# A change to a kernel

A Trainium2 kernel in raw Bass. Each change is traced through the code before it is run; then its result is given, and at the end why.

## The inputs

From the reference program:

~~~python
kernel_name = 'mk_macaron_d2_jaxref_r8_f7df9a'
~~~

The reference program's inputs, by name, type and shape:

~~~text
L0_attn_x: float32 [2, 1024, 256]
L0_attn_ln1_g: float32 [256]
L0_attn_ln1_b: float32 [256]
L0_attn_ln2_g: float32 [256]
L0_attn_ln2_b: float32 [256]
L0_attn_tm_decay: float32 [256]
L0_attn_tm_first: float32 [256]
L0_attn_tm_mk: float32 [1, 1, 256]
L0_attn_tm_mv: float32 [1, 1, 256]
L0_attn_tm_mr: float32 [1, 1, 256]
L0_attn_Wk: float32 [256, 256]
L0_attn_Wv: float32 [256, 256]
L0_attn_Wr: float32 [256, 256]
L0_attn_Wo: float32 [256, 256]
L0_attn_cm_mk: float32 [1, 1, 256]
L0_attn_cm_mr: float32 [1, 1, 256]
L0_attn_Wkey: float32 [1024, 256]
L0_attn_Wval: float32 [256, 1024]
L0_attn_Wcr: float32 [256, 256]
L0_ffn_gate_w: float32 [256, 8]
L0_ffn_w_gate: float32 [8, 256, 176]
L0_ffn_w_up: float32 [8, 256, 176]
L0_ffn_w_down: float32 [8, 176, 256]
L0_ffn_sw_gate: float32 [256, 352]
L0_ffn_sw_up: float32 [256, 352]
L0_ffn_sw_down: float32 [352, 256]
L1_attn_W_in: float32 [768, 256]
L1_attn_b_in: float32 [768]
L1_attn_W_out: float32 [256, 256]
L1_attn_b_out: float32 [256]
L1_ffn_gate_w: float32 [256, 32]
L1_ffn_wg: float32 [32, 256, 96]
L1_ffn_wu: float32 [32, 256, 96]
L1_ffn_wd: float32 [32, 96, 256]
L1_ffn_sg: float32 [256, 192]
L1_ffn_su: float32 [256, 192]
L1_ffn_sd: float32 [192, 256]
~~~

## The kernel

This version passes the check below. Parts that the changes do not touch are left out, as marked.

~~~python
from contextlib import ExitStack
import concourse.bass as bass
from concourse import mybir
F32 = mybir.dt.float32
F32R = mybir.dt.float32r
ACT = mybir.ActivationFunctionType
ALU = mybir.AluOpType
AX = mybir.AxisListType
P = 128
D = 256
KD = D // P
BATCH, SEQ = 2, 1024
NTOK = BATCH * SEQ
BT = 512
NB = NTOK // BT
QB = SEQ // BT
NT = BT // P
# ... lines 18 to 20 left out
SLOT = 2 * CW
# ... lines 22 to 25 left out
        self.routed = width // self.per
        self.shared = -(-shared // P)
        self.C = self.routed + self.shared
        self.slot = [(first_slot + c) % nslots for c in range(self.C)]
NSLOTS = 26
L0 = Ffn(8, 2, 176, 352, 0, NSLOTS)
L1 = Ffn(32, 6, 96, 192, L0.C, NSLOTS)
assert L1.C == NSLOTS
A0_PIECES = 13
A0_HID = 8
A1_PIECES = 5
A0_AT = L0.C * SLOT
# ... lines 38 to 42 left out
assert A0_AT + A0_PIECES * 2 * PW <= A0_SCRATCH and A1_PIECES * 2 * PW <= 4 * SLOT
VEC = ["ln1_g", "ln1_b", "ln2_g", "ln2_b", "tm_first", "tm_mk", "tm_mv", "tm_mr", "cm_mk", "cm_mr", "b_out"]
VCOL = {n: KD * i for i, n in enumerate(VEC)}
BIN = KD * len(VEC)
# ... lines 47 to 53 stand in the diff
    place = [32 * -(-nc.sbuf_base // 32)]
    def sb(name, shape, dt, at=None):
        size = 4
        for n in shape[1:]:
            size *= n
        if at is None:
            at = place[0]
            place[0] += 32 * -(-size // 32)
        return nc.alloc_sbuf_tensor_at(name, shape, dt, offset=at)
    with ExitStack() as ctx:
        def sem(name):
            return ctx.enter_context(nc.semaphore(name))
        wbyte = place[0]
        W = sb("W", [P, NSLOTS * SLOT], F32R)
# ... lines 68 to 76 stand in the diff
        stage_at = place[0]
        stage = sb("stage", [P, 3 * CW], F32)
        ident = sb("ident", [P, P], F32)
        ones = sb("ones", [P, P], F32R)
        vec = sb("vec", [P, NV], F32)
# ... lines 82 to 88 stand in the diff
        Acol = sb("Acol", [P, KD], F32)
        assert place[0] <= nc.sbuf_usable_end
        at0, at1 = wbyte + 4 * A0_SCRATCH, wbyte + 4 * A1_SCRATCH
        x_raw = sb("x_raw", [P, NTOK // P, D], F32, at0)
        XA = sb("XA", [P, KD, BT], F32, at0)
        Hb = sb("Hb", [P, KD, BT + 2], F32, at0 + 4096)
        OP = sb("OP", [P, 2, KD, BT], F32R, at0 + 4096 + 4 * KD * (BT + 2) + 16)
        M = sb("M", [P, KD, BT], F32, stage_at)
        Dl = sb("Dl", [P, KD, BT], F32, stage_at + 4096)
        QQ = sb("QQ", [P, QB, KD, BT], F32, at1)
        XR = sb("XR", [P, QB, KD, BT], F32, at1 + 8192)
        CS = sb("CS", [P, 2, BT], F32, at1 + 16384)
        KK = sb("KK", [P, KD, BT], F32, at1 + 20480)
        ps = ctx.enter_context(nc.psum_tensor("ps", [P, 8, BT], F32))
        YB, GB, AUX = 0, 2, 6
# ... lines 104 to 106 left out
        def piece_w(at, i, part, a):
            a = at + i * 2 * PW + part * PW + a
            return W[:, a:a + P]
        def col(name, k):
            return vec[:, VCOL[name] + k:VCOL[name] + k + 1]
# ... lines 112 to 115 left out
        def xn(b, part):
            return XN[:, bass.ds((b % 2) * 2 + part, 1)].rearrange("p a k t -> p (a k) t")
        def both(row):
            return row.unsqueeze(1).broadcast_to([P, KD, BT])
# ... lines 120 to 124 left out
        w_ready = sem("w_ready")
        x_turned = sem("x_turned")
        x_ready = sem("x_ready")
        cs_landed = sem("cs_landed")
        out_turned = sem("out_turned")
        out_copied = sem("out_copied")
# ... lines 131 to 145 left out
        lni = Ln("lni")
        class FfnSems:
            def __init__(self, name):
                self.gu = sem(name + "_gu")
                self.silu = sem(name + "_silu")
                self.prod = sem(name + "_prod")
                self.gated = sem(name + "_gated")
                self.hi = sem(name + "_hi")
                self.lo = sem(name + "_lo")
                self.down = sem(name + "_down")
# ... lines 156 to 160 left out
                self.turned = sem(name + "_turned")
                self.cb = sem(name + "_cb")
        class Attn0Sems:
            def __init__(self, name):
                self.v = sem(name + "_v")
                self.mixed = sem(name + "_mixed")
# ... lines 167 to 172 stand in the diff
                self.sr = sem(name + "_sr")
        class Attn1Sems:
            def __init__(self, name):
                self.v = sem(name + "_v")
# ... lines 177 to 180 left out
                self.ksum = sem(name + "_ksum")
                self.kstat = sem(name + "_kstat")
# ... lines 183 to 186 left out
                self.mixed = sem(name + "_mixed")
                self.mix_hi = sem(name + "_mix_hi")
                self.mix_lo = sem(name + "_mix_lo")
# ... lines 190 to 195 left out
        piece_of = {}
        def piece(key, src, start, n, free=None):
# ... lines 198 to 245 left out
        def _(pool):
            for i, (src, start, n, free) in enumerate(pieces):
# ... lines 248 to 251 left out
                nc.gpsimd.tensor_scalar(W[:, start:start + n], stage[:, a:a + n], 1.0, 0.0, ALU.mult, ALU.add).then_inc(hi_split, 1)
                pool.wait_ge(hi_split, i + 1)
                nc.gpsimd.tensor_tensor(W[:, start + n:start + 2 * n], stage[:, a:a + n],
                                        W[:, start:start + n].bitcast(F32), ALU.subtract).then_inc(w_ready, 1)
        @block.tensor
        def _(pe):
            mm = nc.tensor.matmul
            def product(dst, terms):
                passes = [(l[0], r[0]) for l, r in terms] + [(l[1], r[0]) for l, r in terms] + [(l[0], r[1]) for l, r in terms]
                for n, (l, r) in enumerate(passes):
                    last = mm(dst, l, r, start=(n == 0), stop=(n == len(passes) - 1))
# ... lines 263 to 270 stand in the diff
                    for k in range(KD):
                        last = mm(ps[:, AUX, t:t + 1], Tm[:, k, t * P:(t + 1) * P], ones[:, 0:1].bitcast(F32), start=(k == 0), stop=(k == KD - 1))
                last.then_inc(L.stat, 1)
            def ln_spread(L, r):
                pe.wait_ge(L.diag, r + 1)
                mm(ps[:, AUX + 1, :], ones[:, :].bitcast(F32), Tm[:, 0, :], start=True, stop=True).then_inc(L.stat, 1)
            pe.wait_ge(x_landed, 16)
            pe.wait_ge(consts_in, 64)
            for b in range(NB):
                if b >= 2:
                    pe.wait_ge(x_ready, b - 1)
                for k in range(KD):
                    for t in range(NT):
                        last = nc.tensor.transpose(ps[:, GB + 2 * (b % 2) + k, t * P:(t + 1) * P],
                                                   x_raw[:, b * NT + t, k * P:(k + 1) * P], ident[:, :])
                last.then_inc(x_turned, 1)
# ... lines 287 to 290 left out
            pe.wait_ge(x_ready, NB)
            def up(f, fs, w_of, n, i, r):
# ... lines 293 to 297 left out
                for u, what in enumerate(("gate", "up")):
                    last = product(ps[:, GB + 2 * (i % 2) + u, :],
# ... lines 300 to 302 left out
            def head(f, fs, w_of, gw, n, r):
                pe.wait_ge(lnj.xn, r + 1)
                for t in range(NT):
                    for k in range(KD):
                        last = mm(ps[:, AUX + 1, t * f.E:(t + 1) * f.E], Cn[:, k, t * P:(t + 1) * P], gw[:, k, :],
                                  start=(k == 0), stop=(k == KD - 1))
                last.then_inc(fs.logits, 1)
                up(f, fs, w_of, n, 0, r)
            def slot(f, fs, w_of, n, t, r, xr, after, attention=None, final=None):
                C = f.C
                def down(i):
                    c = w_of[1][i]
                    pe.wait_ge(fs.lo, t + i + 1)
                    for part_w, part_h in ((0, 0), (1, 0), (0, 1)):
                        for m in range(KD):
                            last = mm(ps[:, YB + m, :], chunk_w(f, c, "down", part_w, m), HL[:, part_h, i % 2, :],
                                      start=(i == 0 and part_w == part_h), stop=(i == C - 1 and part_h == 1))
                    last.then_inc(fs.down, 1)
                for i in range(1, C):
                    up(f, fs, w_of, n, i, r)
                    if i == 2:
                        pe.wait_ge(fs.rep, n + 1)
                        for tile in range(NT):
# ... lines 326 to 334 stand in the diff
                        pe.wait_ge(fs.cb, n + 1)
                        ln_mean(lnj, r + 1)
                    elif i == 7:
# ... lines 338 to 349 stand in the diff
                    down(C - 1)
                if final:
                    pe.wait_ge(x_ready, xr + 1)
                    for tile in range(NT):
                        for k in range(KD):
                            a = (tile % 2) * D + k * P
                            last = nc.tensor.transpose(ps[:, YB + tile // 2, a:a + P], Tm[:, k, tile * P:(tile + 1) * P], ident[:, :])
# ... lines 357 to 375 stand in the diff
                    for part_w, part_h in ((0, 0), (1, 0), (0, 1)):
                        for m in range(KD):
                            last = mm(ps[:, YB + m, :], piece_w(A0_AT, 5 + h, part_w, D + m * P), HL[:, part_h, h % 2, :],
# ... lines 379 to 415 stand in the diff
                            if h >= 2:
                                down(h - 2)
                        down(A0_HID - 2)
                        after()
                        down(A0_HID - 1)
                return do
            def attn1(ph):
                with pe.Fori(0, BATCH) as s:
                    for q in range(QB):
                        b = s * QB + q
                        r = JOBS + NB + b
                        if q == 0:
                            pe.wait_ge(w_ready, piece_of[("a1", A1_PIECES - 1)] + 1)
                        pe.wait_ge(lnj.xn, r + 1)
                        op = [(XN[:, 2 * (q % 2), k, :], XN[:, 2 * (q % 2) + 1, k, :]) for k in range(KD)]
                        for m, bank in enumerate((2, 3, 4, 5, 0, 1, 2, 3)):
                            if m == 0 and q == 0:
                                pe.wait_ge(x_ready, 5 * NB + b)
                            if m == 0 and q == 1:
                                pe.wait_ge(ph.q, b)
                                pe.wait_ge(ph.q2, b)
                            if m == 6:
                                pe.wait_ge(ph.rot, b + 1)
                            product(ps[:, bank, :],
# ... lines 440 to 447 stand in the diff
                    for q in range(QB):
                        b = s * QB + q
                        pe.wait_ge(ph.mix_lo, b + 1)
                        if q == 1:
                            pe.wait_ge(x_ready, 5 * NB + b)
                        for m in range(KD):
                            last = product(ps[:, YB + m, :],
                                           [((piece_w(A1_AT, 4, 0, k * D + m * P), piece_w(A1_AT, 4, 1, k * D + m * P)),
                                             (HL[:, 0, k, :], HL[:, 1, k, :])) for k in range(KD)])
                        last.then_inc(ph.y, 1)
# ... lines 458 to 460 left out
            with pe.Fori(1, NB + 1) as n:
                t, xr = L0.C + (n - 1) * B_ITEMS, NB + 2 * n - 1
# ... lines 463 to 479 left out
        def _(act):
            fn = nc.scalar.activation
            def ln_sq(L, r):
                act.wait_ge(L.centred, r + 1)
                fn(Tm[:, :, :], Cn[:, :, :], ACT.Square).then_inc(L.sq, 1)
            def ln_std(L, r):
                act.wait_ge(L.stat, 3 * r + 2)
# ... lines 487 to 492 stand in the diff
            ln_sq(lnj, 0)
            ln_std(lnj, 0)
            ln_xh(0, 0)
            def copy_out(b):
                act.wait_ge(out_turned, b + 1)
                act.wait_ge(out_free, b + 1)
                fn(stage[:, 0:NT * D], ps[:, YB:YB + 2, :], ACT.Copy).then_inc(out_copied, 1)
            def slot(f, fs, n, t, r, attention=None, final=False):
                C = f.C
                scores = Cn[:, 1, 0:NT * (f.E + 8)].rearrange("p (t e) -> p t e", t=NT)
                if f is L0:
                    act.wait_ge(fs.zed, n + 1)
                    fn(scores[:, :, 0:f.E], scores[:, :, 0:f.E], ACT.Exp).then_inc(fs.score, 1)
                else:
                    act.wait_ge(fs.logits, n + 1)
                    fn(scores[:, :, 0:f.E], ps[:, AUX + 1, 0:NT * f.E].rearrange("p (t e) -> p t e", t=NT),
                       ACT.Sigmoid).then_inc(fs.score, 1)
# ... lines 510 to 518 stand in the diff
                        ln_sq(lnj, r + 1)
                    elif i == 7:
# ... lines 521 to 588 stand in the diff
                    for q in range(QB):
                        b = s * QB + q
                        r = JOBS + NB + b
                        act.wait_ge(ph.kvq, 8 * b + 3)
                        act.wait_ge(ph.v, b * A1_STEPS + 1)
                        fn(KK[:, 1, :], ps[:, 4, :], ACT.Identity, bias=bcol(2)).then_inc(ph.k2, 1)
# ... lines 595 to 597 left out
                        fn(Tm[:, 1, :], KK[:, 1, :], ACT.Square).then_inc(ph.ksq, 1)
                        act.wait_ge(ph.kstat, b + 1)
                        fn(Tm[:, 0, :], ps[:, AUX, :], ACT.Sqrt, scale=float(D)).then_inc(ph.knorm, 1)
                        act.wait_ge(ph.kvq, 8 * b + 8)
                        fn(QQ[:, q, 1, :], ps[:, 3, :], ACT.Identity, bias=bcol(7)).then_inc(ph.q2, 1)
# ... lines 603 to 605 left out
                    for q in range(QB):
                        b = s * QB + q
                        act.wait_ge(ph.mixed, b + 1)
                        fn(HL[:, 0, :, :], KK[:, :, :], ACT.Copy).then_inc(ph.mix_hi, 1)
# ... lines 610 to 615 left out
            act.wait_ge(F0.lo, LAST0 + L0.C)
# ... lines 617 to 623 left out
        def _(dve):
            tt, ts, stt, copy = nc.vector.tensor_tensor, nc.vector.tensor_scalar, nc.vector.scalar_tensor_tensor, nc.vector.tensor_copy
            class Steps:
                def __init__(self, s, base):
                    self.s, self.base, self.n = s, base, 0
                def do(self, ins):
                    self.n += 1
                    ins.then_inc(self.s, 1)
                def sync(self):
                    dve.wait_ge(self.s, self.base + self.n)
            def ln_sum(L, r, src):
# ... lines 635 to 643 stand in the diff
            def ln_diag(L, r):
                st = Steps(L.v, LN_STEPS * r)
                st.n = 2
                dve.wait_ge(L.std, r + 1)
                st.do(nc.vector.reciprocal(rsd[:, 1, :], rsd[:, 0, :]))
                st.sync()
                stt(Tm[:, 0, :].rearrange("p (t j) -> p t j", t=NT), ident[:, :].unsqueeze(1).broadcast_to([P, NT, P]), float(D),
                    rsd[:, 1, :].unsqueeze(2).broadcast_to([P, NT, P]), ALU.mult, ALU.mult).then_inc(L.diag, 1)
            def ln_norm(L, r, dst):
                dve.wait_ge(L.stat, 3 * r + 3)
                tt(dst, Cn[:, :, :], both(ps[:, AUX + 1, :]), ALU.mult).then_inc(L.xnf, 1)
            def ln_xl(r, par):
                dve.wait_ge(lnj.xh, r + 1)
                tt(xn(par, 1), Cn[:, :, :], xn(par, 0).bitcast(F32), ALU.subtract).then_inc(lnj.xn, 1)
# ... lines 658 to 660 left out
            nc.vector.memset(ones[:, :].bitcast(F32), 1.0 / D).then_inc(consts_ready, 1)
# ... lines 662 to 671 left out
            def route(ph, f, b):
# ... lines 673 to 683 left out
                if f is L0:
                    st.do(nc.vector.tensor_reduce(s, logits, AX.X, ALU.max))
                    st.sync()
                    tt(scores[:, :, 0:E], logits, over(s), ALU.subtract).then_inc(ph.zed, 1)
                    dve.wait_ge(ph.score, b + 1)
                    st.do(nc.vector.tensor_reduce(s, scores[:, :, 0:E], AX.X, ALU.add))
                    st.sync()
                    st.do(nc.vector.reciprocal(c, s))
                    st.sync()
                    st.do(tt(scores[:, :, 0:E], scores[:, :, 0:E], over(c), ALU.mult))
# ... lines 694 to 700 stand in the diff
                st.sync()
                if f is L1:
                    st.do(nc.vector.tensor_reduce(s, top8[:, :, 0:K], AX.X, ALU.add))
                    st.sync()
                    st.do(nc.vector.tensor_scalar(s, s, 1e-20, None, ALU.add))
                    st.sync()
# ... lines 707 to 713 stand in the diff
                st.sync()
                st.do(tt(rest[:, :, 0:E], scores[:, :, 0:E], rest[:, :, 0:E], ALU.subtract))
                st.sync()
                if f is L1:
                    st.do(tt(rest[:, :, 0:E], rest[:, :, 0:E], over(c), ALU.mult))
                    st.sync()
                copy(rep, rest[:, :, 0:E].unsqueeze(3).broadcast_to([P, NT, E, f.per])).then_inc(ph.rep, 1)
                assert st.n == (ROUTE0 if f is L0 else ROUTE1), st.n
            def slot(f, fs, n, t, r, xr, attention=None, final=False):
                C = f.C
                here, nxt = xblock(n % NB), xblock((n + 1) % NB)
# ... lines 725 to 737 stand in the diff
                        dve.wait_ge(x_ready, xr)
                        ln_sum(lnj, r + 1, nxt)
                    elif i == 5:
                        ln_centre(lnj, r + 1, nxt)
                    elif i == 7:
                        ln_diag(lnj, r + 1)
                    elif i == 9:
# ... lines 745 to 757 stand in the diff
                src, nxt = xblock(b), xblock((n + 1) % NB)
                prev, cur = Hb[:, :, 0:BT], Hb[:, :, 1:BT + 1]
# ... lines 760 to 766 stand in the diff
                    st.sync()
                    st.do(tt(Dl[:, :, :], cur, prev, ALU.subtract))
                    st.do(copy(column(b % 2 + 1, which), Hb[:, :, BT:BT + 1]))
                    st.sync()
                def mix(name):
# ... lines 772 to 854 stand in the diff
                        st.sync()
                        st.do(tt(Dl[:, :, :], Dl[:, :, :], XA[:, :, :], ALU.add))
                        st.sync()
                        tt(src, src, Dl[:, :, :], ALU.add).then_inc(x_ready, 1)
                        assert st.n == A0_STEPS, st.n
                return do
            def attn1(ph):
                with dve.Fori(0, BATCH) as s:
                    for q in range(QB):
# ... lines 864 to 866 left out
                        dve.wait_ge(lnj.xn, r + 1)
                        st.do(copy(XR[:, q], Cn[:, :, :]))
                        dve.wait_ge(cs_landed, 16 * (b + 1))
                        def rotate(dst, m, bank_a, bank_b):
# ... lines 871 to 873 left out
                            return tt(dst, Tm[:, 0, :], Tm[:, 1, :], ALU.add)
                        dve.wait_ge(ph.kvq, 8 * b + 2)
                        rotate(KK[:, 0, :], 0, 2, 3).then_inc(ph.rot, 1)
# ... lines 877 to 885 stand in the diff
                        dve.wait_ge(ph.knorm, b + 1)
                        st.do(ts(Tm[:, 0, :], Tm[:, 0, :], 1e-12, None, ALU.max))
                        st.sync()
                        st.do(nc.vector.reciprocal(Tm[:, 0, :], Tm[:, 0, :]))
# ... lines 890 to 898 left out
                        tt(QQ[:, q, 0, :], Tm[:, 0, :], Tm[:, 1, :], ALU.add).then_inc(ph.q, 1)
                        nxt = xblock((b + 1) % NB)
                        dve.wait_ge(x_ready, 5 * NB + s * QB)
# ... lines 902 to 908 left out
                    for q in range(QB):
# ... lines 910 to 914 left out
                        for k in range(KD):
                            last = ts(KK[:, k, :], QQ[:, q, k, :], Acol[:, k:k + 1], None, ALU.mult)
# ... lines 917 to 927 left out
            with dve.Fori(1, NB + 1) as n:
                t, xr = L0.C + (n - 1) * B_ITEMS, NB + 2 * n - 1
# ... lines 930 to 937 left out
def chunks(gate, up, down, per):
    import numpy as np
    E, _, H = gate.shape
    C = H // per
# ... lines 942 to 958 left out
def kernel(**inputs):
# ... lines 960 to 971 left out
    rows = {"Q1": np.arange(P), "RQ": pair, "Q2": P + np.arange(P), "K1": D + np.arange(P), "RK": D + pair,
# ... lines 973 to 980 left out
    half = D // 2
# ... lines 982 to 998 left out
~~~

## The check

Each version is built for the chip and then run in the instruction-level simulator with its race detector on. The run must end, and the outputs must be finite and agree with the reference within bounds. A version can fail by a data race, a semaphore race, a deadlock, NaN or inf, wrong values, a read of memory that it has not written, or a refusal by the build. The simulator fills memory that was never written with NaN and refuses most reads of bytes that still belong to an earlier tile.

## Change 1, to the kernel above

~~~diff
--- before.py
+++ after.py
@@ -47,7 +47,7 @@
 NV = BIN + 8
 ROUTE0, ROUTE1 = 9, 9
 LN_STEPS = 3
-A0_STEPS, A1_STEPS = 17, 13
+A0_STEPS, A1_STEPS = 21, 13
 JOBS = 2 * NB
 B_ITEMS = L0.C + A0_HID
 def program(nc, x_in, w0, w1, wa0, wa1, gate0, gate1, vecs, cs, ident_in, out):
@@ -68,9 +68,11 @@
         X = sb("X", [P, NB, KD, BT], F32)
         XN = sb("XN", [P, 4, KD, BT], F32R)
         Cn = sb("Cn", [P, KD, BT], F32)
+        tm_at = place[0]
         Tm = sb("Tm", [P, KD, BT], F32)
-        R = sb("R", [P, 2, BT], F32R)
-        S = sb("S", [P, BT], F32)
+        sum_hi = sb("sum_hi", [P, BT], F32R)
+        sum_lo = sb("sum_lo", [P, BT], F32R, tm_at + 4 * BT)
+        S = sb("S", [P, 2, BT], F32)
         HL = sb("HL", [P, 2, 2, BT], F32R)
         rsd = sb("rsd", [P, 2, NT], F32)
         CB = sb("CB", [P, BT], F32)
@@ -82,7 +84,7 @@
         g0 = sb("g0", [P, KD, L0.E], F32)
         g1 = sb("g1", [P, KD, L1.E], F32)
         epsv = sb("epsv", [P, 1], F32)
-        idle = sb("idle", [P, 1], F32)
+        idle = sb("idle", [P, 2], F32)
         small = sb("small", [P, 2, NT], F32)
         halo = sb("halo", [P, 3, 2, KD], F32)
         apart = sb("apart", [P, QB, KD], F32)
@@ -167,6 +169,9 @@
                 self.mix_hi = sem(name + "_mix_hi")
                 self.mix_lo = sem(name + "_mix_lo")
                 self.proj = sem(name + "_proj")
+                self.v2 = sem(name + "_v2")
+                self.std2 = sem(name + "_std2")
+                self.ww = sem(name + "_ww")
                 self.arg = sem(name + "_arg")
                 self.e2 = sem(name + "_e2")
                 self.sig = sem(name + "_sig")
@@ -263,8 +268,8 @@
                 return last
             def ln_mean(L, r):
                 pe.wait_ge(L.sum_ready, r + 1)
-                mm(ps[:, AUX + 1, :], ones[:, :], R[:, 0, :], start=True, stop=False)
-                mm(ps[:, AUX + 1, :], ones[:, :], R[:, 1, :], start=False, stop=True).then_inc(L.stat, 1)
+                mm(ps[:, AUX + 1, :], ones[:, :], sum_hi[:, :], start=True, stop=False)
+                mm(ps[:, AUX + 1, :], ones[:, :], sum_lo[:, :], start=False, stop=True).then_inc(L.stat, 1)
             def ln_squares(L, r):
                 pe.wait_ge(L.sq, r + 1)
                 for t in range(NT):
@@ -326,9 +331,6 @@
                             last = nc.tensor.transpose(ps[:, AUX, tile * P:(tile + 1) * P],
                                                        Cn[:, 0, tile * P:(tile + 1) * P], ident[:, :])
                         last.then_inc(fs.turned, 1)
-                        pe.wait_ge(x_ready, xr)
-                        if final:
-                            pe.wait_ge(out_copied, n - NB + 1)
                     if attention:
                         attention(i)
                     elif i == 5:
@@ -338,12 +340,18 @@
                         ln_squares(lnj, r + 1)
                     elif i == 9:
                         ln_spread(lnj, r + 1)
-                    if i >= 2:
-                        down(i - 2)
+                    if i == 3:
+                        pe.wait_ge(x_ready, xr)
+                        if final:
+                            pe.wait_ge(out_copied, n - NB + 1)
+                    if i >= 3:
+                        down(i - 3)
+                down(C - 3)
                 down(C - 2)
                 if attention:
+                    attention("ahead of the last product")
                     down(C - 1)
-                    attention(C)
+                    attention("channel mixing")
                 else:
                     if after:
                         after()
@@ -357,19 +365,21 @@
                     last.then_inc(out_turned, 1)
             def attn0(ph, fs, n, t, r, xr, after):
                 b = n - 1
-                op = [(OP[:, 0, k, :], OP[:, 1, k, :]) for k in range(KD)]
-                def project(i):
+                mixed0 = [(OP[:, 0, k, :], OP[:, 1, k, :]) for k in range(KD)]
+                other = r + 1
+                mixed1 = [(xn(other, 0)[:, k], xn(other, 1)[:, k]) for k in range(KD)]
+                def project(piece, i, op):
                     pe.wait_ge(ph.mix_lo, b * 6 + i + 1)
                     for m in range(KD):
                         a = lambda k: k * D + m * P
-                        last = product(ps[:, AUX + m, :], [((piece_w(A0_AT, i, 0, a(k)), piece_w(A0_AT, i, 1, a(k))), op[k])
-                                                           for k in range(KD)])
+                        last = product(ps[:, AUX + m, :],
+                                       [((piece_w(A0_AT, piece, 0, a(k)), piece_w(A0_AT, piece, 1, a(k))), op[k]) for k in range(KD)])
                     last.then_inc(ph.proj, 1)
                 def hidden(h):
                     if h >= 2:
                         pe.wait_ge(fs.lo, t + L0.C + h - 1)
                     product(ps[:, GB + 2 * (h % 2), :],
-                            [((piece_w(A0_AT, 5 + h, 0, k * P), piece_w(A0_AT, 5 + h, 1, k * P)), op[k])
+                            [((piece_w(A0_AT, 5 + h, 0, k * P), piece_w(A0_AT, 5 + h, 1, k * P)), mixed0[k])
                              for k in range(KD)]).then_inc(fs.gu, 1)
                 def down(h):
                     pe.wait_ge(fs.lo, t + L0.C + h + 1)
@@ -379,37 +389,42 @@
                                       start=(h == 0 and part_w == part_h), stop=(h == A0_HID - 1 and part_h == 1))
                     last.then_inc(fs.down, 1)
                 def do(i):
-                    if i == 1:
-                        pe.wait_ge(w_ready, piece_of[("a0", A0_PIECES - 1)] + 1)
                     if i == 2:
-                        ln_mean(lni, 3 * b)
+                        ln_mean(lni, 2 * b)
                     if i == 3:
                         pe.wait_ge(fs.cb, n + 1)
-                        ln_squares(lni, 3 * b)
-                    if i == 4:
-                        ln_spread(lni, 3 * b)
+                        ln_squares(lni, 2 * b)
                     if i == 5:
-                        ln_mean(lni, 3 * b + 1)
-                    if i == 6:
-                        ln_squares(lni, 3 * b + 1)
-                    if i == 7:
-                        ln_spread(lni, 3 * b + 1)
-                    if 9 <= i <= 12:
-                        project(i - 9)
+                        pe.wait_ge(lni.diag, 2 * b + 1)
+                        mm(ps[:, AUX, :], ones[:, :].bitcast(F32), Tm[:, 0, :], start=True, stop=True)
+                        mm(ps[:, AUX + 1, :], ones[:, :].bitcast(F32), Tm[:, 1, :], start=True, stop=True).then_inc(lni.stat, 1)
+                    if i == 8:
+                        pe.wait_ge(w_ready, piece_of[("a0", A0_PIECES - 1)] + 1)
+                        project(0, 0, mixed0)
+                    if i == 9:
+                        pe.wait_ge(ph.ww, b + 1)
+                        project(2, 1, mixed1)
+                    if i == 10:
+                        pe.wait_ge(ph.sig, b + 1)
+                        project(1, 2, mixed0)
+                    if i == 12:
+                        project(3, 3, mixed1)
                     if i == 13:
-                        ln_mean(lni, 3 * b + 2)
-                    if i == L0.C:
-                        ln_squares(lni, 3 * b + 2)
-                        ln_spread(lni, 3 * b + 2)
-                        project(4)
-                        pe.wait_ge(ph.mix_lo, b * 6 + 6)
+                        ln_mean(lni, 2 * b + 1)
+                    if i == "ahead of the last product":
+                        ln_squares(lni, 2 * b + 1)
+                    if i == "channel mixing":
+                        ln_spread(lni, 2 * b + 1)
+                        pe.wait_ge(ph.mix_lo, b * 6 + 5)
                         for h in range(A0_HID):
                             hidden(h)
                             if h == 2:
+                                project(4, 5, mixed1)
+                                pe.wait_ge(x_ready, xr + 1)
+                            if h == 3:
                                 pe.wait_ge(ph.sr, b + 1)
                                 ln_mean(lnj, r + 1)
-                                pe.wait_ge(x_ready, xr + 1)
-                            if h == 4:
+                            if h == 5:
                                 ln_squares(lnj, r + 1)
                             if h == 6:
                                 ln_spread(lnj, r + 1)
@@ -440,8 +455,8 @@
                                     [((piece_w(A1_AT, m // 2, 0, k * D + (m % 2) * P), piece_w(A1_AT, m // 2, 1, k * D + (m % 2) * P)), op[k])
                                      for k in range(KD)]).then_inc(ph.kvq, 1)
                         pe.wait_ge(ph.ksum, b + 1)
-                        mm(ps[:, AUX, :], ones[:, :], R[:, 0, :], start=True, stop=False)
-                        mm(ps[:, AUX, :], ones[:, :], R[:, 1, :], start=False, stop=True).then_inc(ph.kstat, 1)
+                        mm(ps[:, AUX, :], ones[:, :], sum_hi[:, :], start=True, stop=False)
+                        mm(ps[:, AUX, :], ones[:, :], sum_lo[:, :], start=False, stop=True).then_inc(ph.kstat, 1)
                         ln_mean(lnj, r + 1)
                         ln_squares(lnj, r + 1)
                         ln_spread(lnj, r + 1)
@@ -487,6 +502,7 @@
                 fn(rsd[:, 0, :], ps[:, AUX, 0:NT], ACT.Sqrt, bias=epsv[:, :]).then_inc(L.std, 1)
             def ln_xh(r, par):
                 act.wait_ge(lnj.xnf, r + 1)
+                fn(idle[:, 1:2], epsv[:, :], ACT.Copy)
                 fn(xn(par, 0), Cn[:, :, :], ACT.Copy).then_inc(lnj.xh, 1)
             act.sem_inc(out_copied, 1)
             act.wait_ge(consts_ready, 1)
@@ -510,9 +526,18 @@
                 def turned():
                     act.wait_ge(fs.turned, n + 1)
                     fn(CB[:, :], ps[:, AUX, :], ACT.Copy).then_inc(fs.cb, 1)
+                def lead_hidden(i):
+                    if i < f.shared:
+                        act.wait_ge(fs.prod, n * C + i + 1)
+                    else:
+                        act.wait_ge(fs.gated, n * f.routed + i - f.shared + 1)
+                    hidden_hi(fs, t + i, i % 2)
                 for i in range(C):
-                    item(fs, t + i, i % 2, ready=(fs.prod, n * C + i + 1) if i < f.shared else
-                         (fs.gated, n * f.routed + i - f.shared + 1), between=turned if i == 2 else None)
+                    silu(fs, t + i, i % 2)
+                    if i == 2:
+                        turned()
+                    if i > 0:
+                        lead_hidden(i - 1)
                     if attention:
                         attention(i)
                     elif i == 5:
@@ -521,68 +546,72 @@
                         ln_std(lnj, r + 1)
                     elif i == 10:
                         ln_xh(r + 1, r + 1)
+                lead_hidden(C - 1)
                 if attention:
                     attention(C)
                 if final:
                     copy_out(n - NB)
-            def item(fs, t, half, ready, between=None):
+            def silu(fs, t, half):
                 act.wait_ge(fs.gu, t + 1)
-                if not isinstance(t, int) or t > 0:
-                    act.wait_ge(fs.lo, t)
-                fn(S[:, :], ps[:, GB + 2 * half, :], ACT.Silu).then_inc(fs.silu, 1)
-                if between:
-                    between()
-                act.wait_ge(*ready)
+                if not isinstance(t, int) or t > 1:
+                    act.wait_ge(fs.lo, t - 1)
+                fn(S[:, half, :], ps[:, GB + 2 * half, :], ACT.Silu).then_inc(fs.silu, 1)
+            def hidden_hi(fs, t, half):
                 if not isinstance(t, int) or t > 1:
                     act.wait_ge(fs.down, t - 1)
-                fn(HL[:, 0, half, :], S[:, :], ACT.Copy).then_inc(fs.hi, 1)
+                fn(HL[:, 0, half, :], S[:, half, :], ACT.Copy).then_inc(fs.hi, 1)
             def attn0(ph, fs, n, t, r):
                 b = n - 1
-                def lead(i):
+                def lead(i, buf):
                     act.wait_ge(ph.mixed, b * 6 + i + 1)
-                    if i > 0:
-                        act.wait_ge(ph.proj, b * 5 + i)
-                    fn(OP[:, 0], M[:, :, :], ACT.Copy).then_inc(ph.mix_hi, 1)
+                    if buf:
+                        fn(idle[:, 1:2], epsv[:, :], ACT.Copy)
+                    fn(OP[:, 0] if buf == 0 else xn(r + 1, 0), M[:, :, :], ACT.Copy).then_inc(ph.mix_hi, 1)
                 def do(i):
                     if i == 2:
-                        ln_sq(lni, 3 * b)
+                        ln_sq(lni, 2 * b)
                     if i == 3:
-                        ln_std(lni, 3 * b)
-                    if i == 5:
-                        ln_sq(lni, 3 * b + 1)
+                        ln_std(lni, 2 * b)
+                        act.wait_ge(ph.v2, b + 1)
+                        fn(small[:, 1, :], small[:, 0, :], ACT.Sqrt, bias=epsv[:, :]).then_inc(ph.std2, 1)
                     if i == 6:
-                        ln_std(lni, 3 * b + 1)
+                        lead(0, 0)
+                    if i == 7:
+                        lead(1, 1)
                     if i == 8:
-                        lead(0)
+                        act.wait_ge(ph.proj, b * 5 + 1)
+                        for k in range(KD):
+                            last = fn(Cn[:, k, :], ps[:, AUX + k, :], ACT.Identity, bias=col("tm_first", k))
+                        last.then_inc(ph.ww, 1)
+                        lead(2, 0)
                     if i == 9:
+                        act.wait_ge(ph.proj, b * 5 + 2)
+                        fn(Dl[:, :, :], ps[:, AUX:AUX + 2, :], ACT.Sigmoid).then_inc(ph.sig, 1)
                         act.wait_ge(ph.arg, b + 1)
                         fn(Tm[:, :, :], Cn[:, :, :], ACT.Exp)
                         fn(Cn[:, :, :], Cn[:, :, :], ACT.Exp, scale=-1.0).then_inc(ph.e2, 1)
-                        lead(1)
                     if i == 10:
-                        lead(2)
-                    if i == 11:
-                        act.wait_ge(ph.proj, b * 5 + 3)
-                        act.wait_ge(ph.mix_lo, b * 6 + 3)
-                        fn(M[:, :, :], ps[:, AUX:AUX + 2, :], ACT.Sigmoid).then_inc(ph.sig, 1)
-                        lead(3)
+                        lead(3, 1)
                     if i == 13:
-                        ln_sq(lni, 3 * b + 2)
+                        ln_sq(lni, 2 * b + 1)
                     if i == L0.C:
-                        ln_std(lni, 3 * b + 2)
-                        lead(4)
-                        act.wait_ge(ph.proj, b * 5 + 5)
-                        act.wait_ge(ph.mixed, b * 6 + 6)
-                        fn(Dl[:, :, :], ps[:, AUX:AUX + 2, :], ACT.Sigmoid).then_inc(ph.sr, 1)
-                        lead(5)
+                        ln_std(lni, 2 * b + 1)
+                        lead(4, 0)
+                        lead(5, 1)
                         for h in range(A0_HID):
-                            item(fs, t + L0.C + h, h % 2, (fs.silu, t + L0.C + h + 1))
+                            silu(fs, t + L0.C + h, h % 2)
+                            if h > 0:
+                                hidden_hi(fs, t + L0.C + h - 1, (h - 1) % 2)
                             if h == 2:
+                                act.wait_ge(ph.proj, b * 5 + 5)
+                                fn(Dl[:, :, :], ps[:, AUX:AUX + 2, :], ACT.Sigmoid).then_inc(ph.sr, 1)
+                            if h == 3:
                                 ln_sq(lnj, r + 1)
-                            if h == 4:
+                            if h == 5:
                                 ln_std(lnj, r + 1)
                             if h == 6:
                                 ln_xh(r + 1, r + 1)
+                        hidden_hi(fs, t + L0.C + A0_HID - 1, 1)
                 return do
             def attn1(ph):
                 with act.Fori(0, BATCH) as s:
@@ -635,9 +664,9 @@
                 st = Steps(L.v, LN_STEPS * r)
                 st.do(tt(Tm[:, 0, :], src[:, 0], src[:, 1], ALU.add))
                 st.sync()
-                st.do(copy(R[:, 0, :], Tm[:, 0, :]))
+                st.do(copy(sum_hi[:, :], Tm[:, 0, :]))
                 st.sync()
-                tt(R[:, 1, :], Tm[:, 0, :], R[:, 0, :].bitcast(F32), ALU.subtract).then_inc(L.sum_ready, 1)
+                tt(sum_lo[:, :], Tm[:, 0, :], sum_hi[:, :].bitcast(F32), ALU.subtract).then_inc(L.sum_ready, 1)
             def ln_centre(L, r, src):
                 dve.wait_ge(L.stat, 3 * r + 1)
                 tt(Cn[:, :, :], src, both(ps[:, AUX + 1, :]), ALU.subtract).then_inc(L.centred, 1)
@@ -694,7 +723,7 @@
                 else:
                     dve.wait_ge(ph.score, b + 1)
                 st.sync()
-                nc.vector.memset(idle[:, :], 0.0)
+                nc.vector.memset(idle[:, 0:1], 0.0)
                 for t in range(NT):
                     last = nc.vector.max(top8[:, t, :], scores[:, t, :])
                 st.do(last)
@@ -707,7 +736,7 @@
                     st.do(nc.vector.reciprocal(c, s))
                 st.do(nc.vector.memset(top8[:, :, K:8], -1.0))
                 st.sync()
-                nc.vector.memset(idle[:, :], 0.0)
+                nc.vector.memset(idle[:, 0:1], 0.0)
                 for t in range(NT):
                     last = nc.vector.match_replace(rest[:, t, :], top8[:, t, :], scores[:, t, :], 0.0)
                 st.do(last)
@@ -725,13 +754,15 @@
                 route(fs, f, n)
                 for i in range(C):
                     dve.wait_ge(fs.silu, t + i + 1)
-                    tt(S[:, :], S[:, :], ps[:, GB + 2 * (i % 2) + 1, :], ALU.mult).then_inc(fs.prod, 1)
+                    rows = S[:, i % 2, :]
+                    tt(rows, rows, ps[:, GB + 2 * (i % 2) + 1, :], ALU.mult).then_inc(fs.prod, 1)
                     if i >= f.shared:
                         if i == f.shared:
                             dve.wait_ge(fs.cb, n + 1)
                         dve.wait_ge(fs.prod, n * C + i + 1)
-                        tt(S[:, :], S[:, :], CB[:, :], ALU.mult).then_inc(fs.gated, 1)
-                    remainder(fs, t + i, i % 2)
+                        tt(rows, rows, CB[:, :], ALU.mult).then_inc(fs.gated, 1)
+                    if i > 0:
+                        remainder(fs, t + i - 1, (i - 1) % 2)
                     if attention:
                         attention(i)
                     elif i == 3:
@@ -745,13 +776,14 @@
                         ln_norm(lnj, r + 1, Cn[:, :, :])
                     elif i == 10:
                         ln_xl(r + 1, r + 1)
+                remainder(fs, t + C - 1, (C - 1) % 2)
                 dve.wait_ge(fs.down, t + C)
                 stt(Tm[:, :, :] if final else here, ps[:, YB:YB + 2, :], 0.5, here, ALU.mult, ALU.add).then_inc(x_ready, 1)
                 if attention:
                     attention(C)
             def remainder(fs, t, half):
                 dve.wait_ge(fs.hi, t + 1)
-                tt(HL[:, 1, half, :], S[:, :], HL[:, 0, half, :].bitcast(F32), ALU.subtract).then_inc(fs.lo, 1)
+                tt(HL[:, 1, half, :], S[:, half, :], HL[:, 0, half, :].bitcast(F32), ALU.subtract).then_inc(fs.lo, 1)
             def attn0(ph, fs, n, t, r, xr):
                 b = n - 1
                 st = Steps(ph.v, b * A0_STEPS)
@@ -760,7 +792,7 @@
                 def column(at, which):
                     return halo[:, bass.ds(at, 1), which, :].rearrange("p a k -> p k a")
                 def shifted(which, gain, shift):
-                    dve.wait_ge(lni.xnf, 3 * b + which + 2)
+                    dve.wait_ge(lni.xnf, 2 * b + which + 1)
                     for k in range(KD):
                         st.do(ts(Hb[:, k, 1:BT + 1], Cn[:, k, :], col(gain, k), col(shift, k), ALU.mult, ALU.add))
                     st.do(copy(Hb[:, :, 0:1], column(b % 2, which)))
@@ -772,83 +804,99 @@
                     for k in range(KD):
                         last = stt(M[:, k, :], Dl[:, k, :], col(name, k), Hb[:, k, 0:BT], ALU.mult, ALU.add)
                     last.then_inc(ph.mixed, 1)
-                def split(i):
+                def split(i, hi, lo):
                     dve.wait_ge(ph.mix_hi, b * 6 + i + 1)
-                    tt(OP[:, 1], M[:, :, :], OP[:, 0].bitcast(F32), ALU.subtract).then_inc(ph.mix_lo, 1)
+                    tt(lo, M[:, :, :], hi.bitcast(F32), ALU.subtract).then_inc(ph.mix_lo, 1)
                     dve.wait_ge(ph.mix_lo, b * 6 + i + 1)
+                mixed0, mixed1 = (OP[:, 0], OP[:, 1]), (xn(r + 1, 0), xn(r + 1, 1))
+                def diagonal(dst, column):
+                    return stt(dst.rearrange("p (t j) -> p t j", t=NT), ident[:, :].unsqueeze(1).broadcast_to([P, NT, P]), float(D),
+                               column.unsqueeze(2).broadcast_to([P, NT, P]), ALU.mult, ALU.mult)
                 def do(i):
-                    if i == 1:
-                        dve.wait_ge(x_ready, xr)
-                        ln_sum(lni, 3 * b, src)
+                    if i == 0:
+                        ln_sum(lni, 2 * b, src)
                     if i == 2:
-                        ln_centre(lni, 3 * b, src)
+                        ln_centre(lni, 2 * b, src)
                     if i == 3:
-                        ln_diag(lni, 3 * b)
+                        inverse, v2 = rsd[:, 1, :], small[:, 0, :]
+                        dve.wait_ge(lni.std, 2 * b + 1)
+                        norm = Steps(lni.v, LN_STEPS * 2 * b)
+                        norm.n = 2
+                        norm.do(nc.vector.reciprocal(inverse, rsd[:, 0, :]))
+                        norm.sync()
+                        st.do(tt(v2, inverse, ps[:, AUX, 0:NT], ALU.mult))
+                        st.sync()
+                        tt(v2, v2, inverse, ALU.mult).then_inc(ph.v2, 1)
+                        dve.wait_ge(lni.stat, 2 * b * 3 + 2)
+                        st.do(diagonal(Tm[:, 0, :], inverse))
                     if i == 4:
-                        ln_norm(lni, 3 * b, XA[:, :, :])
-                        dve.wait_ge(lni.xnf, 3 * b + 1)
-                        ln_sum(lni, 3 * b + 1, XA)
+                        inverse, both_inverse = rsd[:, 1, :], small[:, 0, :]
+                        dve.wait_ge(ph.std2, b + 1)
+                        st.do(nc.vector.reciprocal(small[:, 1, :], small[:, 1, :]))
+                        st.sync()
+                        st.do(tt(both_inverse, small[:, 1, :], inverse, ALU.mult))
+                        st.sync()
+                        diagonal(Tm[:, 1, :], both_inverse).then_inc(lni.diag, 1)
                     if i == 5:
-                        ln_centre(lni, 3 * b + 1, XA[:, :, :])
+                        dve.wait_ge(lni.stat, 2 * b * 3 + 3)
+                        dve.wait_ge(w_ready, piece_of[("a0", A0_PIECES - 1)] + 1)
+                        st.do(tt(XA[:, :, :], Cn[:, :, :], both(ps[:, AUX, :]), ALU.mult))
+                        st.sync()
+                        ln_norm(lni, 2 * b, Cn[:, :, :])
                     if i == 6:
-                        ln_diag(lni, 3 * b + 1)
+                        shifted(0, "ln1_g", "ln1_b")
+                        mix("tm_mk")
                     if i == 7:
-                        ln_norm(lni, 3 * b + 1, Cn[:, :, :])
-                        dve.wait_ge(w_ready, piece_of[("a0", A0_PIECES - 1)] + 1)
-                        shifted(0, "ln1_g", "ln1_b")
+                        split(0, *mixed0)
+                        mix("tm_mr")
                     if i == 8:
-                        mix("tm_mk")
-                        split(0)
+                        split(1, *mixed1)
+                        mix("tm_mv")
                     if i == 9:
-                        kp = ps[:, AUX:AUX + 2, :]
-                        dve.wait_ge(ph.proj, b * 5 + 1)
-                        for k in range(KD):
-                            st.do(ts(Cn[:, k, :], kp[:, k, :], col("tm_first", k), -1e38, ALU.add, ALU.max))
-                        st.sync()
-                        for k in range(KD):
-                            last = stt(Cn[:, k, :], kp[:, k, :], col("tm_first", k), Cn[:, k, :], ALU.add, ALU.subtract)
-                        last.then_inc(ph.arg, 1)
-                        mix("tm_mv")
-                        split(1)
+                        dve.wait_ge(ph.ww, b + 1)
+                        st.do(ts(Tm[:, :, :], Cn[:, :, :], -1e38, None, ALU.max))
+                        st.sync()
+                        tt(Cn[:, :, :], Cn[:, :, :], Tm[:, :, :], ALU.subtract).then_inc(ph.arg, 1)
+                        split(2, *mixed0)
                     if i == 10:
-                        mix("tm_mr")
-                        dve.wait_ge(ph.proj, b * 5 + 2)
+                        dve.wait_ge(ph.proj, b * 5 + 3)
                         dve.wait_ge(ph.e2, b + 1)
                         st.do(tt(Tm[:, :, :], Tm[:, :, :], ps[:, AUX:AUX + 2, :], ALU.mult))
                         st.sync()
                         st.do(tt(Tm[:, :, :], Tm[:, :, :], Cn[:, :, :], ALU.mult))
-                        split(2)
+                        st.sync()
+                        tt(M[:, :, :], Dl[:, :, :], Tm[:, :, :], ALU.mult).then_inc(ph.mixed, 1)
                     if i == 11:
-                        st.sync()
-                        dve.wait_ge(ph.sig, b + 1)
-                        tt(M[:, :, :], M[:, :, :], Tm[:, :, :], ALU.mult).then_inc(ph.mixed, 1)
-                        split(3)
+                        split(3, *mixed1)
                     if i == 12:
                         dve.wait_ge(ph.proj, b * 5 + 4)
                         st.do(tt(XA[:, :, :], XA[:, :, :], ps[:, AUX:AUX + 2, :], ALU.add))
                         st.sync()
-                        ln_sum(lni, 3 * b + 2, XA)
+                        ln_sum(lni, 2 * b + 1, XA)
                     if i == 13:
-                        ln_centre(lni, 3 * b + 2, XA[:, :, :])
+                        ln_centre(lni, 2 * b + 1, XA[:, :, :])
                     if i == L0.C:
-                        ln_diag(lni, 3 * b + 2)
-                        ln_norm(lni, 3 * b + 2, Cn[:, :, :])
+                        ln_diag(lni, 2 * b + 1)
+                        ln_norm(lni, 2 * b + 1, Cn[:, :, :])
                         shifted(1, "ln2_g", "ln2_b")
+                        mix("cm_mk")
+                        split(4, *mixed0)
                         mix("cm_mr")
-                        split(4)
-                        mix("cm_mk")
-                        split(5)
+                        split(5, *mixed1)
                         for h in range(A0_HID):
-                            remainder(fs, t + L0.C + h, h % 2)
+                            if h > 0:
+                                remainder(fs, t + L0.C + h - 1, (h - 1) % 2)
                             if h == 0:
                                 ln_sum(lnj, r + 1, nxt)
-                            if h == 2:
+                            if h == 3:
                                 ln_centre(lnj, r + 1, nxt)
-                            if h == 4:
+                            if h == 5:
                                 ln_diag(lnj, r + 1)
                             if h == 6:
                                 ln_norm(lnj, r + 1, Cn[:, :, :])
+                            if h == 7:
                                 ln_xl(r + 1, r + 1)
+                        remainder(fs, t + L0.C + A0_HID - 1, 1)
                         dve.wait_ge(fs.down, t + B_ITEMS)
                         dve.wait_ge(ph.sr, b + 1)
                         st.do(tt(Dl[:, :, :], Dl[:, :, :], ps[:, YB:YB + 2, :], ALU.mult))
@@ -877,9 +925,9 @@
                         dve.wait_ge(ph.ksq, b + 1)
                         st.do(tt(Tm[:, 0, :], Tm[:, 0, :], Tm[:, 1, :], ALU.add))
                         st.sync()
-                        st.do(copy(R[:, 0, :], Tm[:, 0, :]))
-                        st.sync()
-                        tt(R[:, 1, :], Tm[:, 0, :], R[:, 0, :].bitcast(F32), ALU.subtract).then_inc(ph.ksum, 1)
+                        st.do(copy(sum_hi[:, :], Tm[:, 0, :]))
+                        st.sync()
+                        tt(sum_lo[:, :], Tm[:, 0, :], sum_hi[:, :].bitcast(F32), ALU.subtract).then_inc(ph.ksum, 1)
                         dve.wait_ge(ph.kvq, 8 * b + 5)
                         for k in range(KD):
                             st.do(stt(KK[:, k, :], ps[:, (5, 0)[k], :], bcol(3 + k), KK[:, k, :], ALU.add, ALU.mult))
~~~

### Trace

1. The diff in order.
- `A0_STEPS` 17 to 21.
- `R` becomes `sum_hi` plus `sum_lo`, the latter at `tm_at + 4 * BT`, which is `Tm[:, 1]`. `S` gets two halves. `idle` gets two columns.
- New semaphores `v2`, `std2`, `ww`.
- PE: `down` lags by three; `x_ready` wait moves to i == 3; attn0 products reordered, `mixed1` living in `xn(r + 1)`; the first two norms share one pass using AUX and AUX+1.
- ACT: `item` splits into `silu` and `hidden_hi`, the latter one item late; `lead` gets a buffer choice; the bias add and sigmoid move.
- DVE: `remainder` one item late; attn0 rewritten.

2. Space. `R` was 2·512·4 = 4096 bytes and `sum_hi` is 2048; `S` goes from 2048 to 4096. `idle` stays inside its 32-byte pad. The net change is zero.

3. Step counts. do(3) has 2, do(4) 2, do(5) 1, `shifted(0)` 5, do(9) 1, do(10) 2, do(12) 1, `shifted(1)` 5, tail 2: 21, so `assert st.n == A0_STEPS` holds. For `lni`, `ln_sum` makes 2 steps and `norm` the third, with base `LN_STEPS * 2 * b`. `diag`, `std`, `xnf` each move by two per block, matching `2 * b`.

4. Does `sum_lo` in `Tm[:, 1]` collide? `ln_mean` reads it and increments `stat`; DVE centres after `3 * r + 1`; ACT squares into `Tm` after `centred`. In attn1 the K sum reads `Tm[:, 1]`, syncs twice, then writes `sum_lo`. In do(4) `Tm[:, 1]` is rewritten after `lni.stat` reached 6b+2. For the final transposes of `Tm`, the next `ln_sum` at i == 3 follows `remainder(2)`, whose `hi` needs `down(0)`, issued by PE after those transposes. The Trainium skill's TensorE page says matmuls start and complete in program order. Closed.

5. Shared norm. `small[:, 0, :]` is written by DVE, read by ACT behind `ph.v2`, and overwritten after `ph.std2`. AUX is read by ACT, then by DVE behind `lni.std`; PE rewrites it after `lni.diag`. Row 0 spreads inverse, row 1 the product of both inverses; the `float(D)` factor cancels the 1/D in `ones`. `XA` is written after the `w_ready` wait. Values agree.

6. Mixed buffers. `proj` order is piece 0, 2, 1, 3, 4 with mixed items 0, 1, 2, 3, 5 and names mk, mr, mv, gated value, cm_mr: consistent. `lead(2, 0)` overwrites `OP[:, 0]` after `proj` 5b+1. `lead(3, 1)` overwrites `xn(r + 1, 0)` after `mixed` 6b+4, which follows `proj` 5b+3. `ln_xh(r + 1, r + 1)` follows the spread at h == 6, after `project(4, 5, mixed1)`. ACT's sigmoid overwrites `Dl` at i == 9; was `mix("tm_mv")` finished with it? `lead(2, 0)` on ACT waited `mixed` 6b+3 first, so yes.

7. PSUM AUX. project(0) after `mix_lo` 6b+1; project(2) after `ph.ww`; project(1) after `ph.sig`; project(3) after `mix_lo` 6b+4, past DVE's read. `ln_mean(lnj)` waits `ph.sr`. No open bank.

8. Deadlock? With L0.C = 14 (11 routed, 3 shared), ACT step i waits `down(i - 3)`, which PE issues after its own do(i). So PE do(i) may need only DVE or ACT do(≤ i-1). do(2) needs DVE do(0); do(3) needs ACT do(2); do(5) DVE do(4); do(8) DVE do(7); do(9) ACT and DVE do(8); do(10) do(9); do(12) DVE do(11); do(13) DVE do(12). After the loop `down(11)` releases `lead_hidden(13)`, and "ahead of the last product" needs ACT do(13). All progress.

9. Channel mixing progress. h = 2: `project(4, 5)` waits `mix_lo` 6b+6, reached before DVE's h loop. h = 3: `sr` comes from ACT h = 2. h = 5 needs `sq` from ACT h = 3, h = 6 needs `diag` from DVE h = 5. ACT h = 3 waits for down(0), done by PE at h = 2; ACT h = 7 for down(4), done at h = 6. `hidden_hi` of item 7 needs down(5), issued at h = 7. It ends.

10. Removed waits. DVE loses `x_ready` before `ln_sum(lni, ...)`. Source block b was written by DVE in the previous slot, and `route` syncs on later DVE steps before do(0), so that write is finished if completion is in issue order, as those syncs already assume for loops where only the last instruction increments.

11. The old `item` in channel mixing had `ready=(fs.silu, t + L0.C + h + 1)`: ACT waited for its own silu before copying `S` into `HL`. What replaces it? In the FFN slot `lead_hidden` waits `fs.prod` or `fs.gated`, which follow silu through DVE. In channel mixing only `hidden_hi(fs, t + L0.C + h - 1, ...)` remains, and it waits `fs.down` alone.

12. ACT order by hand: silu0, silu1, hi0, silu2, hi1, ..., silu7, hi6, hi7. For hi(h-1) with h ≥ 2, silu(h) waits `fs.lo` for item h-2, hence for hi(h-2), which was issued after silu(h-1); an in-order completion covers the read. For hi0 there is nothing: silu1 waits `gu` (PE hidden(1) waits on no silu) and `fs.lo` ≥ t+14, the slot's own last item; hi0 waits `fs.down` ≥ t+13. Neither depends on silu0 writing `S[:, 0]`.

13. The end has the same gap. hi7 reads `S[:, 1]` from silu7, with only hi6 between. Its wait, `fs.down` ≥ t+20, needs items up to h = 5. No wait implies silu7 is complete.

14. Does one intervening instruction suffice? The Trainium skill's VectorE page says a same-engine read after write is not made safe by the drain; it measures that one intervening DVE op removes the stale read, but reports the vendor's compiler treating such an edge as needing a semaphore. For ScalarE the queue is FIFO, which is issue order. The printed code elsewhere places an own-engine wait before such reads (`st.sync()`, `dve.wait_ge(fs.prod, ...)`, `lni.xnf`).

15. Weighing. Counts, aliases, banks and progress close. The riskiest aliased write, the sigmoid into `Dl`, is closed by ACT's `mixed` wait in `lead(2, 0)`. Left over are the reads of `S` by hi0 and hi7, present on every schedule without a completion wait on the writer. If the detector counts same-engine accesses as ordered only by a semaphore, it reports `S` in the first attn0 block. If the intervening instruction counts, the version passes. The forecast is a data race on `S`.

Verdict before the run: it fails with a data race (chance of passing: 36 in 100).

### Result

The version failed with a data race.

~~~text
RaceCondition: Single-core race (core 0)
READ(S_56) without proper synchronization with prior op WRITE(S_56) which is Activation instruction #88, but this READ is only synchronized with Activation instructions through #85.
Prior Instruction I-5517 : ACT Activation wait:S[f0_lo]>=R[Activation_tmp_5469] out=[dt.float32@S_56_set:[[1024, 128], [1, 512]]] in=[dt.float32@ps_set+1024:[[4096, 128], [1, 512]], 0, 1, 0] func=ActivationFunctionType.Silu  update:S[f0_silu]++1
Current Instruction I-5524 : ACT Activation wait:S[f0_down]>=R[Activation_tmp_5469] out=[dt.float32r@HL_57_set:[[2048, 128], [1, 512]]] in=[dt.float32@S_56_set:[[1024, 128], [1, 512]], 0, 1, 0] func=ActivationFunctionType.Copy  update:S[f0_hi]++1
~~~

## Trying a fix

Steps 11 and 12 found this: writer #88 is silu0 of channel mixing, waiting `f0_lo`; the reader is hi0, waiting `f0_down` and synchronized only through #85. One silu wait inside `hidden_hi` covers hi0 and also hi7 of step 13.

~~~diff
--- before.py
+++ after.py
@@ -558,4 +558,5 @@
                 fn(S[:, half, :], ps[:, GB + 2 * half, :], ACT.Silu).then_inc(fs.silu, 1)
             def hidden_hi(fs, t, half):
+                act.wait_ge(fs.silu, t + 1)
                 if not isinstance(t, int) or t > 1:
                     act.wait_ge(fs.down, t - 1)
~~~

Item `t` makes increment `t + 1` of `fs.silu`, issued on ACT before its `hidden_hi`, so the wait proves the write of `S` complete and cannot deadlock. The next silu's increment may precede the wait, but follows the counted one on the same engine; PE's `kvq` increments are already waited for that way. Step counts and space stay unchanged. The remaining risk is a fault later in channel mixing or in the second layer, which the first run never reached. Chance of passing: 80 in 100.

The patched version passed the check.

The pass confirms that the wait inside `hidden_hi` covers every ScalarE copy of `S`, hi7 included, with progress intact; the patched version was not run on a chip. The patch cures the fault. In the FFN slots the wait repeats what `fs.prod` or `fs.gated` already proves, so it adds a wait but no order there. The change's lag of one item stays, and the printed code shows no other place to mend.

## Why change 1 failed

The rule comes from the message: a ScalarE read of bytes that an earlier ScalarE instruction wrote needs a wait or an explicit drain that covers that write; queue position does not count. Before the change, `item` ran `act.wait_ge(*ready)` between the two, and in channel mixing `ready` named the silu's own count, which protected the copy.

For a chip it is unclear: the Trainium skill's VectorE page reports stale same-engine reads between adjacent instructions and, for VectorE, none after one intervening op. Here silu1 intervenes, and that measurement was not of ScalarE.

The trace in hindsight. Steps 11 and 12 decided it, and both hold. The result settles the doubt of step 14: the intervening silu1 does not order the pair for the detector. The message does not name hi7 of step 13; the patched version guards it by the same line, so no run shows whether hi7 alone would have been reported. The pass also shows that the removed `x_ready` wait of step 10 draws no report, and that the counts and buffer aliases of steps 3 to 7 hold in the check.

To carry over. When a helper that issues a write and its same-engine read is split to pipeline items, list every wait the helper performed, and check that each call site still has a completion wait covering the write, first and last trips included.
